# A change to a kernel

A Trainium2 kernel in Tile. Each change is traced through the code before it is run; then its result is given, and at the end why.

## The inputs

The reference program's inputs, by name, type and shape:

~~~text
x: float32 [32, 128, 128]
ctx_1024: float32 [32, 128, 128]
mask_BxS2_bf1: bool [32, 128]
mask_BxS_ik0: int32 [32, 128]
L0_xattn_Wq: float32 [128, 128]
L0_xattn_bq: float32 [128]
L0_xattn_Wk: float32 [128, 128]
L0_xattn_bk: float32 [128]
L0_xattn_Wv: float32 [128, 128]
L0_xattn_bv: float32 [128]
L0_xattn_Wo: float32 [128, 128]
L0_xattn_bo: float32 [128]
L0_ffn_w_gate: float32 [128, 8]
L0_ffn_w1: float32 [8, 128, 512]
L0_ffn_w2: float32 [8, 512, 128]
L1_xattn_Wq: float32 [128, 1024]
L1_xattn_Wkv: float32 [128, 2048]
L1_xattn_Wout: float32 [1024, 128]
L1_xattn_bout: float32 [128]
L1_ffn_w1: float32 [128, 512]
L1_ffn_b1: float32 [512]
L1_ffn_w2: float32 [512, 128]
L1_ffn_b2: float32 [128]
~~~

## The kernel

This version passes the check below. Parts that the changes do not touch are left out, as marked.

~~~python
import heapq
import math
from contextlib import ExitStack
from types import SimpleNamespace
import concourse.bass as bass
import concourse.tile as tile
from concourse import mybir
from concourse.masks import make_identity
from concourse._compat import with_exitstack
F16 = mybir.dt.float16
F32 = mybir.dt.float32
I32 = mybir.dt.int32
# ... lines 13 to 16 left out
PSUM = bass.MemoryType.PSUM
# ... lines 18 to 28 left out
):
# ... lines 30 to 33 left out
    H = 16
# ... lines 35 to 40 left out
    TS = 256
    TJ = TS // 128
# ... lines 43 to 47 left out
    const = ctx.enter_context(tc.tile_pool(name="const", bufs=1))
# ... lines 49 to 51 left out
    pools = {}
    def open_psum(stack, **banks):
        for k, n in banks.items():
            pools[k] = stack.enter_context(tc.tile_pool(name=f"ps_{k}", bufs=n, space=PSUM))
    def bank(kind, shape, name, dt=F32):
        return pools[kind].tile(shape, dt, tag=kind, name=name)
    xs = const.tile([128, NT, 128], F32, name="xs")
    xf = x.rearrange("b s d -> (b s) d").rearrange("(t p) d -> p t d", p=128)
    of = out.rearrange("b s d -> (b s) d").rearrange("(t p) d -> p t d", p=128)
    def load_x(g):
        nc.sync.dma_start(xs[:, 4 * g : 4 * g + 4, :], xf[:, 4 * g : 4 * g + 4, :])
    ident = const.tile([128, 128], F32, name="ident")
    make_identity(nc, ident)
    identh = const.tile([128, 128], F16, name="identh")
    nc.vector.tensor_copy(identh, ident)
    ones2 = const.tile([2, 512], F16, name="ones2")
    nc.gpsimd.memset(ones2, 1.0)
    mhalf = const.tile([128, 4], F32, name="mhalf")
# ... lines 70 to 75 stand in the diff
        n = 1
        for d in shape[1:]:
            n *= d
        if len(shape) == 3:
            hif, lof = hi.rearrange("p a b -> p (a b)"), lo.rearrange("p a b -> p (a b)")
        else:
            hif, lof = hi, lo
        w = min(n, 512)
        for i, c in enumerate(range(0, n, w)):
            st = {}
# ... lines 86 to 88 left out
            def high(c=c, st=st):
                nc.scalar.activation(hif[:, c : c + w], st["w"], AF.Copy, scale=WS)
            def low(c=c, st=st):
                nc.vector.scalar_tensor_tensor(
                    lof[:, c : c + w], st["w"], WS, hif[:, c : c + w], ALU.mult, ALU.subtract
                )
            flow.chain(
                pos + step * i, (SP, DMA, load), (ACT, acost(w) + 0.04, high), (DVE, vcost(w), low),
                gives=[gives], bank="stage",
            )
        return hi, lo
    def load_bias_rows(flow, pos, pool, stage, src, n, name, scale, gives):
        rows = pool.tile([2, n], F16, name=f"{name}_rows")
        st = {}
# ... lines 103 to 105 left out
        def high():
            nc.scalar.activation(rows[0:1, :], st["b"], AF.Copy, scale=scale)
        def low():
            st["l"] = stage.tile([1, n], F16, tag=f"blo{n}", name=f"blo_{name}", bufs=1)
            nc.vector.scalar_tensor_tensor(st["l"], st["b"], scale, rows[0:1, :], ALU.mult, ALU.subtract)
        def place():
            nc.sync.dma_start(rows[1:2, :], st["l"])
        flow.chain(pos, (SP, DMA, load), (ACT, 0.2, high), (DVE, 0.2, low), (SP, DMA, place), gives=[gives], bank="bias")
        return rows
    def mm3(o, a, b, first=True, last=True):
        ah, al = a
        bh, bl = b
        nc.tensor.matmul(o, ah, bl, start=first, stop=False)
        nc.tensor.matmul(o, ah, bh, start=False, stop=False)
        nc.tensor.matmul(o, al, bh, start=False, stop=last)
    def split(hi, lo, src, scale=1.0):
        nc.scalar.activation(hi, src, AF.Copy, scale=scale)
        if scale == 1.0:
            nc.vector.tensor_tensor(lo, src, hi, ALU.subtract)
        else:
            nc.vector.scalar_tensor_tensor(lo, src, scale, hi, ALU.mult, ALU.subtract)
    def layer_norm(t0, n, name, st, on_act, need):
# ... lines 128 to 132 left out
        def aggr(j):
            def f():
                if j == 0:
                    st["mv"] = pools["ln"].tile([128, n, 2], F32, tag=f"mv{n}{name}", name=f"mv_{name}_{t0}")
                nc.vector.bn_aggr(st["mv"][:, j, :], st.pop("b6"))
            return f
        def var():
            rstd = pools["ln"].tile([128, n], F32, tag=f"rstd{n}{name}", name=f"rs_{name}_{t0}")
# ... lines 141 to 144 left out
        def shift():
            nb = pools["ln"].tile([128, n], F32, tag=f"nb{n}{name}", name=f"nb_{name}_{t0}")
            nc.vector.scalar_tensor_tensor(nb, st["mv"][:, :, 0], -1.0, st["rstd"], ALU.mult, ALU.mult)
            st["nb"] = nb
        def norm(j):
            def f():
                if j == 0:
                    st["xn"] = pools["ln"].tile([128, max(n, 2), 128], F32, tag=f"xn{max(n, 2)}{name}", name=f"xn_{name}_{t0}")[:, :n, :]
                xn, src = st["xn"][:, j, :], xs[:, t0 + j, :]
                if on_act:
                    nc.scalar.activation(
                        xn, src, AF.Identity, bias=st["nb"][:, j : j + 1], scale=st["rstd"][:, j : j + 1]
                    )
                else:
                    nc.gpsimd.tensor_scalar(
                        xn, src, st["mv"][:, j, 0:1], st["rstd"][:, j : j + 1], ALU.subtract, ALU.mult
# ... lines 161 to 165 left out
        ops += [(DVE, 0.07, var), (POOL, 0.96 if n == 4 else 0.63, root)]
        if on_act:
            return ops + [(DVE, 0.07, shift)] + [(ACT, 0.39, norm(j)) for j in range(n)]
        return ops + [(POOL, 0.98, norm(j)) for j in range(n)]
    def flip(t0, n, name, st):
        def turn():
            p = bank("mm", [128, 512], f"lnps_{name}_{t0}")
            for j in range(n):
                nc.tensor.transpose(p[:, 128 * j : 128 * j + 128], st["xn"][:, j, :], ident)
            st["tp"] = p
        def hi():
            h = pools["ln"].tile([128, 128 * max(n, 2)], F16, tag=f"xnh{max(n, 2)}", name=f"xnh_{name}_{t0}")[:, : 128 * n]
            nc.scalar.copy(h, st["tp"][:, : 128 * n])
            st["xh"] = h
        def lo():
            l = pools["ln"].tile([128, 128 * max(n, 2)], F16, tag=f"xnl{max(n, 2)}", name=f"xnl_{name}_{t0}")[:, : 128 * n]
# ... lines 182 to 197 stand in the diff
            self.ops, self.free, self.when, self.left, self.n = [], {}, {}, {}, 0
        def chain(self, pos, *ops, needs=(), gives=(), bank=None):
            prev = None
            for i, (eng, cost, fn, *more) in enumerate(ops):
                last = i == len(ops) - 1
                cost, lag = cost if isinstance(cost, tuple) else (cost, 0.0)
                o = SimpleNamespace(
                    pos=pos + 1e-3 * i, seq=self.n, eng=eng, cost=cost, lag=lag, fn=fn, prev=prev, start=None,
                    needs=list(more[0]) if more else [], gives=list(more[1]) if len(more) > 1 else [],
                    take=bank if i == 0 else None, drop=bank if last else None,
                )
                self.n += 1
                if i == 0:
                    o.needs += list(needs)
                if last:
                    o.gives += list(gives)
                for k in o.gives:
# ... lines 215 to 221 stand in the diff
            after, wait = {}, {}
            def arm(o, t, src):
                o.at = max(o.at, t + (0.12 if src == o.eng else 0.2))
                o.deps -= 1
                if o.deps == 0:
                    ready[o.eng].append(o)
                    heapq.heappush(events, o.at)
            events = [0.0] + list(self.free.values())
            for o in todo:
                o.at, o.deps = 0.0, 1
                if o.prev is not None and o.prev.start is None:
                    o.deps += 1
                    after.setdefault(o.prev.seq, []).append(o)
                elif o.prev is not None:
                    o.at = max(o.at, o.prev.start + o.prev.cost + o.prev.lag)
                for k in o.needs:
# ... lines 238 to 240 left out
                    else:
                        o.at = max(o.at, self.when[k] + 0.2)
# ... lines 243 to 246 left out
            while len(placed) < len(todo):
                if not events:
                    stuck = [o for o in todo if o.start is None and o.deps == 0][:8] or [o for o in todo if o.start is None][:8]
                    raise RuntimeError(f"stuck: {[(o.pos, o.eng, o.fn.__qualname__, o.needs) for o in stuck]}")
                t = heapq.heappop(events)
                for d in [d for d in drops if d[0] <= t]:
                    drops.remove(d)
                    self.room[d[1]] += 1
                while front < len(todo) and todo[front].start is not None:
                    front += 1
                limit = todo[front].pos + window if front < len(todo) else 0.0
                for e, queue in ready.items():
                    if self.free.get(e, 0.0) > t:
                        continue
                    best = None
                    for o in queue:
                        if o.at <= t and o.pos <= limit and (o.take is None or self.room[o.take] > 0):
# ... lines 264 to 269 stand in the diff
                    o.start = t
                    if e == PE and t < cold:
                        o.cost *= 2
                    placed.append(o)
                    if o.take is not None:
                        self.room[o.take] -= 1
                    self.free[e] = t + o.cost
                    end = t + o.cost + o.lag
                    heapq.heappush(events, self.free[e])
                    heapq.heappush(events, t)
                    if o.drop is not None:
# ... lines 281 to 290 left out
            for end, kind in drops:
                self.room[kind] += 1
            for o in sorted(placed, key=lambda o: (o.start, o.seq)):
                o.fn()
# ... lines 295 to 311 left out
    def route_init():
        def offsets():
            nc.gpsimd.iota(iot, [[-1, E]], base=E, channel_multiplier=0, allow_small_or_imprecise_dtypes=True)
            nc.gpsimd.iota(eoff, [[REG, E]], base=0, channel_multiplier=0, allow_small_or_imprecise_dtypes=True)
            nc.gpsimd.tensor_copy(bcur, eoff)
        def ranks():
            nc.gpsimd.memset(ltri, 1.0)
            nc.gpsimd.affine_select(
                out=ltri, in_=ltri, pattern=[[1, 128]], compare_op=ALU.is_gt, fill=0.0, base=0, channel_multiplier=-1
# ... lines 321 to 338 left out
    def route(flow, pos, t0, n):
        st = {}
# ... lines 341 to 354 left out
        def top(k):
# ... lines 356 to 362 left out
            def first():
# ... lines 364 to 453 left out
    open_psum(psa, mm=3, sq=2, st=2, av=1)
    flow = Flow(mm=3, sq=2, st=2, av=1, stage=3, bias=1)
    with ExitStack() as c0:
        wp = c0.enter_context(tc.tile_pool(name="w0", bufs=1))
        pools["ln"] = c0.enter_context(tc.tile_pool(name="ln0", bufs=2))
        sp = c0.enter_context(tc.tile_pool(name="s0", bufs=2))
        pp = c0.enter_context(tc.tile_pool(name="p0", bufs=4))
# ... lines 461 to 630 left out
        def maxes(flow, pos, g):
# ... lines 632 to 653 left out
            def turn():
                st["psm"] = bank("mm", [32, 512], f"psm_{g}", F16)
                for j in range(4):
                    nc.tensor.transpose(
                        st["psm"][:, 128 * j : 128 * j + 128], st["mab"][:, j, :, :].rearrange("q h a -> q (h a)"), identh
                    )
# ... lines 660 to 681 left out
        def attend(flow, pos, g):
            state = {}
# ... lines 684 to 697 left out
            def values(j, p):
                def f():
# ... lines 700 to 702 left out
                    av = state["av"]
# ... lines 704 to 710 left out
            def keep(j):
                def f():
                    ot = sp.tile([128, 4, 128], F32, tag="ot", name=f"ot_{g}_{j}")
# ... lines 714 to 716 left out
            def turn1(j):
                def f():
                    ot = state.pop(("ot", j))
                    pst = bank("mm", [128, 4, 4, 32], f"pst_{g}_{j}")
# ... lines 721 to 730 left out
            def scale(j):
                def f():
                    on = sp.tile([128, 4, 4, 8], F32, tag="on", name=f"on_{g}_{j}")
# ... lines 734 to 739 left out
            def turn2(j):
                def f():
                    on = state.pop(("on", j))
                    pst = bank("mm", [128, 512], f"pst_{g}_{j}")
# ... lines 744 to 746 left out
            def o_hi(j):
                def f():
                    state[("oh", j)] = sp.tile([128, 128], F16, tag="oh", name=f"oh_{g}_{j}")
                    nc.scalar.copy(state[("oh", j)], state[("t", j)][:, :128])
                return f
            def o_lo(j):
                def f():
                    state[("ol", j)] = sp.tile([128, 128], F16, tag="ol", name=f"ol_{g}_{j}")
                    nc.vector.tensor_tensor(state[("ol", j)], state.pop(("t", j))[:, :128], state[("oh", j)], ALU.subtract)
                return f
            def o_proj(j):
                def f():
                    pso = bank("mm", [128, 512], f"pso_{g}_{j}")
# ... lines 760 to 763 left out
            def resid(j):
                def f():
                    xt = xs[:, 4 * g + j, :]
# ... lines 767 to 794 left out
        def wprep(e, half):
# ... lines 796 to 800 left out
            def high():
                st["wt"] = stage.tile([128, 2, 512], F16, tag="wt", name=f"wt_{e}_{half}", bufs=2)
                nc.scalar.activation(st["wt"][:, 0, :], st["w"], AF.Copy, scale=WS)
            def low():
# ... lines 805 to 835 left out
        first, second, spare = route_init()
        flow.chain(-2, first, second, spare, gives=["rinit"])
        flow.chain(40, (POOL, 1.0, map_init), gives=["minit"])
        for g in range(G):
            base = 16.0 * g
# ... lines 841 to 849 left out
            for half in range(2):
                load, high, low, store = wprep(g, half)
# ... lines 852 to 862 left out
        tiles = tl([128, E], F32, "tiles")
# ... lines 864 to 898 left out
        flow.chain(pos, (DVE, 0.07, ends), needs=[("cnt", NT), "rinit"], gives=["endi"])
# ... lines 900 to 920 left out
    def expert_tiles(flow, pos, mo, wrow, rowi):
        st = {}
        wbuf = [mo.tile([128, 4, 512], F16, name=f"wbuf_{i}", bufs=1) for i in range(NBW)]
        def xload(t):
            def f():
                v = nc.sync.value_load(rowi[0:1, t : t + 1], min_val=0, max_val=NROW - TS)
                xt = mo.tile([128, TJ, 128], F32, tag="xt", name=f"xt_{t}", bufs=4)
# ... lines 928 to 935 left out
        def turn(t):
            def mm():
                xt = st.pop(("x", t))
                p = bank("mm", [128, 512], f"psxt_{t}")
                for j in range(TJ):
                    nc.tensor.transpose(p[:, 128 * j : 128 * j + 128], xt[:, j, :], ident)
                st[("p", t)] = p
            def high():
                hi = mo.tile([128, TS], F16, tag="xth", name=f"xth_{t}", bufs=3)
                nc.scalar.copy(hi, st[("p", t)][:, :TS])
                st[("hi", t)] = hi
            def low():
                lo = mo.tile([128, TS], F16, tag="xtl", name=f"xtl_{t}", bufs=3)
                hi = st.pop(("hi", t))
                nc.vector.tensor_tensor(lo, st.pop(("p", t))[:, :TS], hi, ALU.subtract)
                st[("t", t)] = (hi, lo)
            return mm, high, low
        def hidden(t, half):
            fs = slice(2 * half, 2 * half + 2)
            def mm():
                wb = wbuf[t % NBW]
                if half == 0:
                    st[("h", t)] = (
                        mo.tile([128, 4, TS], F16, tag="hh", name=f"hh_{t}"),
                        mo.tile([128, 4, TS], F16, tag="hl", name=f"hl_{t}"),
                    )
                psh = bank("st", [128, 2, TS], f"psh_{t}_{half}")
                for i in range(2):
                    c = slice(128 * (2 * half + i), 128 * (2 * half + i) + 128)
                    mm3(psh[:, i, :], (wb[:, 0, c], wb[:, 1, c]), st[("t", t)])
                st[("ps", t, half)] = psh
            def high():
                nc.scalar.activation(st[("h", t)][0][:, fs, :], st[("ps", t, half)], AF.Relu)
            def low():
                hh, hl = st[("h", t)]
                nc.vector.scalar_tensor_tensor(
                    hl[:, fs, :], st.pop(("ps", t, half)), 0.0, hh[:, fs, :], ALU.max, ALU.subtract
                )
            return mm, high, low
        def outp(t, j):
            def f():
# ... lines 977 to 981 left out
                tok = slice(128 * j, 128 * j + 128)
                for f_ in range(4):
                    c = slice(128 * f_, 128 * f_ + 128)
                    mm3(psy[:, j, :], (hh[:, f_, tok], hl[:, f_, tok]), (wb[:, 2, c], wb[:, 3, c]), first=f_ == 0, last=f_ == 3)
            return f
        def result(t):
            st[("yo", t)] = mo.tile([128, TJ, 128], F32, tag="y", name=f"y_{t}", bufs=3)
            nc.scalar.activation(st[("yo", t)], st.pop(("y", t))[:, :TJ, :], AF.Copy, scale=IWS * IWS)
        def store(t):
            nc.sync.dma_start(yd[TS * t : TS * t + TS, :].rearrange("(a p) d -> p a d", p=128), st.pop(("yo", t)))
        for t in range(NTILE):
            b = pos + t
            flow.chain(
                b - 3.0, (SP, (0.85, 2.0), xload(t)), needs=["xd", "map"] + ([("xt2", t - 3)] if t >= 3 else []),
                gives=[("xl", t)],
            )
            flow.chain(
                b - 2.5, (SP, (0.85, 3.5), wload(t)), needs=["wd", "map"] + ([("yo", t - NBW)] if t >= NBW else []),
                gives=[("wl", t)],
            )
            m, h, l = turn(t)
            flow.chain(
                b - 1.2, (PE, 0.22, m), (ACT, acost(TS), h), (DVE, vcost(TS), l),
                needs=[("xl", t)] + ([("hid", t - 2)] if t >= 2 else []), gives=[("xt2", t)], bank="mm",
            )
            for half in range(2):
                m, h, l = hidden(t, half)
                flow.chain(
                    b + 0.3 * half, (PE, mcost(6, TS), m, [], [("hid", t)]), (ACT, acost(512), h), (DVE, vcost(512), l),
                    needs=[("xt2", t), ("wl", t)] + ([("yo", t - 2)] if t >= 2 else []), gives=[("hh", t)], bank="st",
                )
            flow.chain(
                b + 1.05, (PE, mcost(12, 128), outp(t, 0)), (PE, mcost(12, 128), outp(t, 1), [], [("yo", t)]),
                (ACT, acost(256), lambda t=t: result(t)), needs=[("hh", t)], gives=[("yr", t)], bank="sq",
            )
            flow.chain(b + 1.4, (SP, DMA, lambda t=t: store(t)), needs=[("yr", t)], gives=["yd"])
# ... lines 1018 to 1024 stand in the diff
        xp = c0.enter_context(tc.tile_pool(name="x1", bufs=2))
        vp = c0.enter_context(tc.tile_pool(name="v1", bufs=1))
        c1 = c0.enter_context(ExitStack())
        pools["ln"] = c1.enter_context(tc.tile_pool(name="lnr", bufs=2))
        mo = c1.enter_context(tc.tile_pool(name="mo", bufs=2))
        stage = c1.enter_context(tc.tile_pool(name="stage1", bufs=2))
        for i in range(2):
            route(flow, MB - 20 + 3 * i, NT - 4 + 2 * i, 2)
        wrow, rowi = tile_map(flow, MB - 10)
        flow.room["stage"] = 2
# ... lines 1035 to 1038 left out
        L1["o"] = load_split(flow, MB + 13, wp, stage, wout1, [128, 8, 128], "wout1", "wo1", step=1.0)
        L1["w1"] = load_split(flow, MB + 16, wp, stage, w1f, [128, 512], "w1f", "wf")
        L1["w2"] = load_split(flow, MB + 17, wp, stage, w2f, [128, 4, 128], "w2f", "wf")
        L1["bo"] = load_bias_rows(flow, MB + 18, wp, stage, bout1, 128, "bout1", WS, "wo1")
        L1["b2"] = load_bias_rows(flow, MB + 19, wp, stage, b2f, 128, "b2f", WS * WS, "wf")
        L1["b1"] = wp.tile([128, 4], F32, name="b1c")
        flow.chain(
            MB + 20, (SP, DMA, lambda: nc.sync.dma_start(L1["b1"], b1f)),
# ... lines 1047 to 1050 left out
        hot = wp.tile([65, H, 128], F16, name="hot1")
        negk = wp.tile([65, 128], F16, name="negk")
        mrow = [wp.tile([65, HT], F16, name=f"mrow1_{i}") for i in range(2)]
        vaug = [
            (vp.tile([128, H, 65], F16, name=f"vh1_{i}"), vp.tile([128, H, 64], F16, name=f"vl1_{i}")) for i in range(NV)
# ... lines 1056 to 1059 left out
        hotf = wp.tile([65, H], F32, name="hotf1")
        def setup_rows():
            nc.gpsimd.memset(hotf, 0.0)
            for b in (0, 32):
                nc.gpsimd.affine_select(
                    out=hotf, in_=hotf, pattern=[[-1, H]], compare_op=ALU.not_equal,
                    fill=-1.0, base=-b, channel_multiplier=1,
# ... lines 1067 to 1071 left out
        def setup_hot():
            nc.vector.tensor_copy(hot, hotf.unsqueeze(2).to_broadcast([65, H, 128]))
        flow.chain(MB - 7, (POOL, 1.5, setup_v), gives=["vone"])
        flow.chain(MB + 3, (POOL, 1.5, setup_rows), (DVE, 1.2, setup_hot), gives=["rows1"])
        kq, cxs = {}, {}
        def ctx_units(h):
# ... lines 1078 to 1084 left out
            def high():
# ... lines 1086 to 1088 left out
            def low():
# ... lines 1090 to 1096 left out
        def k_units(h):
            st = {}
            def unit(cp):
                c2 = slice(2 * cp, 2 * cp + 2)
                def mm():
                    if cp == 0:
                        kq[("k", h)] = kvp.tile([128, 2, 8, HT], F16, tag="k2", name=f"k2_{h}", bufs=NK)
                    if ("kl", cp // 2) not in st:
                        st[("kl", cp // 2)] = xp.tile([128, 4, HT], F16, tag="klt", name=f"klt_{h}_{cp}")
                    p = bank("mm", [128, 2, HT], f"psk1_{h}_{cp}")
                    for i in range(2):
                        mm3(p[:, i, :], col(Wk, 2 * cp + i), cxs[h])
                    st[cp] = p
                def high():
                    nc.scalar.activation(kq[("k", h)][:, 0, c2, :], st[cp], AF.Copy, scale=IWS)
                def low():
# ... lines 1113 to 1118 left out
            def stack(half):
                cc = slice(4 * half, 4 * half + 4)
# ... lines 1121 to 1129 left out
        def q_units(h, st):
            def unit(cp):
                a = 2 * (cp % 2)
                def mm():
                    if cp == 0:
                        kq[("q", h)] = pools["q"].tile([128, 2, 8, HT], F16, tag="q2", name=f"q2_{h}")
                        kq[("ql", h)] = pools["q"].tile([128, 8, HT], F16, tag="ql", name=f"ql1_{h}")
                    if ("n", cp // 2) not in st:
                        st[("n", cp // 2)] = xp.tile([128, 4, HT], F16, tag="qn", name=f"qn_{h}_{cp}")
                    p = bank("mm", [128, 2, HT], f"psq1_{h}_{cp}")
                    for i in range(2):
                        mm3(p[:, i, :], col(L1["q"], 2 * cp + i), st["xt"])
                    st[cp] = p
                def high():
                    qn = st[("n", cp // 2)]
                    nc.scalar.activation(qn[:, a : a + 2, :], st[cp], AF.Copy, scale=IWS * 0.125)
                def low():
# ... lines 1147 to 1161 left out
        def combine(t):
# ... lines 1163 to 1172 left out
            def add(k):
                def f():
                    xt = xs[:, t, :]
# ... lines 1176 to 1178 left out
        def maxes(h, parts):
            st = {}
            def unit(j, p):
                par = p % 2
                def mm():
                    if not st:
                        st["m"] = xp.tile([128, 2, H], F32, tag="m", name=f"m1_{h}")
                    k2, q2 = kq[("k", h)], kq[("q", h)]
                    tok = slice(128 * j, 128 * j + 128)
                    sq = bank("sq", [128, 4, 128], f"sq1_{h}_{j}_{p}")
                    for r in range(4):
                        c = 4 * (p // 2) + r
                        nc.tensor.matmul(sq[:, r, :], q2[:, par, c, tok], k2[:, par, c, tok], start=True, stop=True)
                    st[(j, p)] = sq
# ... lines 1193 to 1197 left out
            def rows(j0, n):
# ... lines 1199 to 1202 left out
                def turn():
                    psm = bank("mm", [16, 512], f"psm1_{h}_{j0}")
                    for j in range(n):
                        nc.tensor.transpose(psm[:, 128 * j : 128 * j + 128], st["m"][:, j0 + j, :], ident)
                    st["ps"] = psm
                def high():
                    nc.scalar.copy(mrow[h % 2][0:16, tok], st["ps"][:, : 128 * n])
                def low():
                    mr = mrow[h % 2]
                    nc.vector.tensor_tensor(mr[32:48, tok], st.pop("ps")[:, : 128 * n], mr[0:16, tok], ALU.subtract)
                return less, turn, high, low
            return {(j, p): unit(j, p) for j in range(2) for p in range(4)}, [rows(j0, n) for j0, n in parts]
        def v_unit(t, c):
            st = {}
            def mm():
                p = bank("mm", [128, 512], f"psv1_{t}_{c}")
                mm3(p, col(cxs[t // 2], t % 2), col(Wv, c, 512))
                st["p"] = p.rearrange("p (h d) -> p h d", d=64)
            def high():
                nc.scalar.activation(vaug[t % NV][0][:, 8 * c : 8 * c + 8, 0:64], st["p"], AF.Copy, scale=IWS)
            def low():
                vh, vl = vaug[t % NV]
                nc.vector.scalar_tensor_tensor(
                    vl[:, 8 * c : 8 * c + 8, :], st.pop("p"), IWS, vh[:, 8 * c : 8 * c + 8, 0:64], ALU.mult, ALU.subtract
                )
            return mm, high, low
        state = {}
        def scores(t, p):
            h, j = t // 2, t % 2
            st = {}
            def mm():
                mr = mrow[h % 2]
                k2, q2, ql = kq[("k", h)], kq[("q", h)], kq[("ql", h)]
                tok = slice(128 * j, 128 * j + 128)
                par = p % 2
                rows = slice(64 * par, 64 * par + 64)
                s = bank("st", [128, 4, 128], f"st1_{t}_{p}")
                for i in range(4):
                    c = 4 * (p // 2) + i
                    hd = 2 * c + par
                    o = s[:, i, :]
                    nc.tensor.matmul(o, k2[rows, par, c, tok], ql[rows, c, tok], start=True, stop=False)
                    nc.tensor.matmul(o, k2[:, par, c, tok], q2[:, par, c, tok], start=False, stop=False)
                    nc.tensor.matmul(o, negk[64:65, :], mr[64:65, tok], start=False, stop=False)
                    nc.tensor.matmul(o, hot[:, hd, :], mr[:, tok], start=False, stop=True)
                st["s"] = s
            def high():
                st["h"] = pp.tile([128, 4, 128], F16, tag="ph", name=f"ph1_{t}_{p}")
                nc.scalar.activation(st["h"], st["s"], AF.Exp)
            def full():
# ... lines 1253 to 1259 stand in the diff
        def values(t, p):
# ... lines 1261 to 1268 stand in the diff
                for i in range(4):
                    hd = 2 * (4 * (p // 2) + i) + par
                    nc.tensor.matmul(av[:, i, :], ph[:, i, :], vh[:, hd, :], start=True, stop=False)
                    nc.tensor.matmul(av[:, i, 0:64], ph[:, i, :], vl[:, hd, :], start=False, stop=False)
                    nc.tensor.matmul(av[:, i, :], pl[:, i, :], vh[:, hd, :], start=False, stop=True)
                st["av"] = av
            def recip():
                st["rd"] = sp.tile([128, 4], F32, tag="rd", name=f"rd1_{t}_{p}")
# ... lines 1277 to 1318 stand in the diff
            def resid():
                xt = xs[:, t, :]
                nc.vector.scalar_tensor_tensor(xt, st.pop("p")[:, :128], IWS, xt, ALU.mult, ALU.add)
            return [mm(0), mm(1)], resid
        def ffn(t0, n):
# ... lines 1324 to 1330 stand in the diff
                    if fp == 0:
                        st["h"] = (
                            sp.tile([128, 4, HT], F16, tag="fh", name=f"fh_{t0}", bufs=1)[:, :, :w],
                            sp.tile([128, 4, HT], F16, tag="fl", name=f"fl_{t0}", bufs=1)[:, :, :w],
                        )
                    psh = bank("mm", [128, 2, w], f"psf_{t0}_{fp}")
                    for i in range(2):
                        mm3(psh[:, i, :], col(L1["w1"], 2 * fp + i), st["xt"])
                    st[("p", fp)] = psh
                def high():
                    for i in range(2):
                        f = 2 * fp + i
                        nc.scalar.activation(
                            st["h"][0][:, f, :], st[("p", fp)][:, i, :], AF.Relu, bias=L1["b1"][:, f : f + 1]
                        )
                def full():
                    st[("f", fp)] = sp.tile([128, 2, HT], F32, tag="ff", name=f"ff_{t0}_{fp}")[:, :, :w]
                    for i in range(2):
                        f = 2 * fp + i
                        nc.vector.tensor_scalar(
                            st[("f", fp)][:, i, :], st[("p", fp)][:, i, :], L1["b1"][:, f : f + 1], 0.0, ALU.add, ALU.max
                        )
                def low():
                    hh, hl = st["h"]
                    nc.gpsimd.tensor_tensor(hl[:, fs, :], st.pop(("f", fp)), hh[:, fs, :], ALU.subtract)
                return mm, high, full, low
            def u_y(j):
                def f():
# ... lines 1359 to 1363 left out
                    for k in range(4):
                        a = (hh[:, k, 128 * j : 128 * j + 128], hl[:, k, 128 * j : 128 * j + 128])
                        mm3(o, a, (w2[0][:, k, :], w2[1][:, k, :]), first=k == 0, last=False)
                    nc.tensor.matmul(o, ones2[:, :128], L1["b2"], start=False, stop=True)
                return f
            def total():
                st["yo"] = sp.tile([128, 2, 128], F32, tag="yo", name=f"yo_{t0}", bufs=1)[:, :n, :]
# ... lines 1371 to 1375 left out
            return norm, flips, [u_h(0), u_h(1)], [u_y(j) for j in range(n)], total, store
        def lay(pos, unit, costs, **kw):
            flow.chain(pos, *[(e, c, f) for (e, c), f in zip(costs, unit)], **kw)
        PROJ = ((PE, mcost(6, 256)), (ACT, acost(512)), (DVE, vcost(512)))
        def past(key, i, d):
            return [(key, i - d)] if i >= d else []
        def ctx_work(h, pos):
            load, high, low, _, _ = ctx_units(h)
# ... lines 1384 to 1389 left out
            for cp, unit in enumerate(units):
                m, hi, lo = unit
# ... lines 1392 to 1396 left out
            for half, (odd, cross, even) in enumerate(stacks):
                flow.chain(
                    pos + 2 * half + 1.5, (SP, DMA, odd), needs=[("ku", h, half)], gives=[("kodd", h, half), ("k2", h)]
                )
                flow.chain(pos + 2 * half + 1.5, (SP, DMA, cross), needs=[("ku", h, half)], gives=[("kst", 2 * h + half), ("k2", h)])
                flow.chain(
                    pos + 2 * half + 1.6, (SP, DMA, even), needs=[("kodd", h, half)], gives=[("kst", 2 * h + half), ("k2", h)]
                )
        def v_work(t, pos):
            for c in range(2):
                m, hi, lo = v_unit(t, c)
                flow.chain(
                    pos + c, (PE, mcost(3, 512), m, [], [("vp1", t // 2)]), (ACT, acost(512), hi), (DVE, vcost(512), lo),
                    needs=[("cx1", t // 2), "wv1", "vone"] + past("val1", t, NV), gives=[("v1", t)], bank="mm",
# ... lines 1411 to 1416 left out
        with tc.manual_schedule():
            flow.run(400)
        c1.close()
        psa.close()
        open_psum(c0, mm=4, sq=1, st=2, av=1)
        flow.room.update(mm=4, sq=1, st=2, av=1)
        pools["ln"] = c0.enter_context(tc.tile_pool(name="ln1", bufs=2))
        pools["q"] = c0.enter_context(tc.tile_pool(name="q1", bufs=3))
        sp = c0.enter_context(tc.tile_pool(name="s1", bufs=2))
        pp = c0.enter_context(tc.tile_pool(name="p1", bufs=4))
        for h in range(HG):
            base = LB + 8.0 * h
            if h >= NK:
                ctx_work(h, base - 17.4)
            _, _, _, load_mask, masks = ctx_units(h)
            flow.chain(base - 8, (SP, DMA, load_mask), (DVE, 0.2, masks), needs=["rows1"] + past("sc1", h, 2), gives=[("mask", h)])
            for i in range(2):
                t = 2 * h + i
                gathers, adds = combine(t)
                for k in range(2):
                    n = 2 * t + k
                    flow.chain(
                        base - 26 + n - 4 * h, (POOL, (1.04, 1.6), gathers[k]), needs=["yd", "ypos"] + past("ya", n, 4),
                        gives=[("yg", n)],
                    )
                    flow.chain(
                        base - 22 + n - 4 * h, (DVE, 0.27, adds[k]), needs=[("yg", n), "gate"] + ([("ya", n - 1)] if k else []),
                        gives=[("ya", n), ("x2", t)],
                    )
            st = {}
# ... lines 1447 to 1453 stand in the diff
                flow.chain(
                    base - 13.9 + cp, (PE, mcost(6, 256), m, [], [("qp", h)]), (ACT, acost(512), hi, [], [("qh", h, cp // 2)]),
                    (DVE, vcost(512), lo), needs=[("xt1", h), "wq1"] + past("sc1", h, 3) + past("qst", 2 * h + cp // 2, 2),
                    gives=[("ql1", h), ("qst", 2 * h + cp // 2)], bank="mm",
                )
            for half in range(2):
                flow.chain(
                    base - 12.4 + 2 * half, *[(SP, (0.63, 2.0 if i == 3 else 0.0), f) for i, f in enumerate(stacks[half])],
                    needs=[("qh", h, half)], gives=[("q2", h), ("qst", 2 * h + half)],
# ... lines 1463 to 1468 left out
            for i, (j, p) in enumerate(order):
                lay(
                    base - 8.9 + i, units[(j, p)], ((PE, mcost(4, 128)), (DVE, vcost(512))), needs=[("k2", h), ("q2", h)],
                    gives=[("m1", h, j if h == 0 else 0)], bank="sq",
                )
            for i, (less, turn, high, low) in enumerate(rows):
                w = 128 * (3 - len(rows))
                flow.chain(base - 1.4, (DVE, 0.1, less), needs=[("m1", h, i)], gives=[("ml", h, i)])
                lay(
                    base - 1.3, (turn, high, low), ((PE, 0.1 * (3 - len(rows))), (ACT, acost(w)), (DVE, vcost(w))),
                    needs=[("ml", h, i), "rows1"] + past("sc1", h, 2), gives=[("mr", h, i)], bank="mm",
                )
            for i in range(2):
                t = 2 * h + i
                b = base + 4 * i
                if t >= NV:
                    v_work(t, b - 3.5)
                for p in range(4):
                    n = 4 * t + p
                    m, high, full, low = scores(t, p)
                    flow.chain(
                        b + p, (PE, mcost(16, 128), m, [], [("sc1", h)]), (ACT, acost(512), high, past("va1", n, 4)),
                        (ACT, acost(512), full, past("pl", n, 3), [("s1", n)]), bank="st",
                        needs=[("mr", h, i if h == 0 else 0), ("mask", h), ("ql1", h), ("k2", h), ("q2", h)],
                    )
                    flow.chain(b + p + 0.2, (POOL, 1.11, low), needs=[("s1", n)], gives=[("pl", n)])
# ... lines 1495 to 1523 stand in the diff
                    flow.chain(e + 4.6 + 0.5 * fp, (POOL, 0.05 + 0.00207 * 2 * w, low), needs=[("ff", t0, fp)], gives=[("fh", t0)])
                flow.chain(
                    e + 6, *[(PE, mcost(13, 128), y, [], [("fy", h)]) for y in ys], (DVE, vcost(w), total),
                    needs=[("fh", t0)], gives=[("fo", t0)], bank="mm",
                )
                flow.chain(e + 6.5, (SP, DMA, store), needs=[("fo", t0)], gives=["out"])
        with tc.manual_schedule():
            flow.run(100)
_OUTS = [((32, 128, 128), "float32")]
# ... lines 1533 to 1580 left out
~~~

## The check

Each version is built for the chip and then run in the instruction-level simulator with its race detector on. The run must end, and the outputs must be finite and agree with the reference within bounds. A version can fail by a data race, a semaphore race, a deadlock, NaN or inf, wrong values, a read of memory that it has not written, or a refusal by the build. The simulator fills memory that was never written with NaN and refuses most reads of bytes that still belong to an earlier tile. Tile gives a tile its slot at its first write; tiles of one tag take their slots in the order in which the code first writes them, while other ready work may be reordered; a deadlock over slots is found when the kernel is built. The race detector takes semaphore waits and drains, with what follows from them, as order. Queue order serves between TensorE's matmuls and transposes, except in the row-tile case below; on another engine it does not order a compute instruction's write after an earlier compute instruction's read, whatever the distance. It also counts as data races, when nothing orders them, two engines on one PSUM bank and 32-partition quadrant, reads included; two matmuls from different row tiles of one tiling mode into one bank and quadrant; and two Pool instructions in which different Q7 cores both read or both write the same 16 partitions, the cores being counted from each operand's start partition. A wait on an engine's compute instruction covers its earlier compute instructions. Most reads of SBUF or PSUM bytes last written under another tensor's name are refused, padding included.

## Change 1, to the kernel above

~~~diff
--- before.py
+++ after.py
@@ -70,6 +70,15 @@
     nc.gpsimd.memset(mhalf, -0.5)
     warm = const.tile([128, 1], F32, name="warm")
     nc.scalar.activation(warm, mhalf[:, 0:1], AF.Exp)
+    PE, ACT, DVE, POOL, SP = "PE", "ACT", "DVE", "POOL", "SP"
+    DMA = (0.63, 2.0)
+    TDMA = (0.63, 2.6)
+    def acost(n):
+        return 0.05 + 0.00084 * n
+    def vcost(n):
+        return 0.06 + 0.00106 * n
+    def mcost(n, cols):
+        return n * (0.003 + cols / 2400.0)
     def load_split(flow, pos, pool, stage, src, shape, name, gives, bufs=2, step=0.0):
         hi = pool.tile(shape, F16, name=f"{name}_hi")
         lo = pool.tile(shape, F16, name=f"{name}_lo")
@@ -182,16 +191,21 @@
             nc.vector.tensor_tensor(l, st["tp"][:, : 128 * n], st["xh"], ALU.subtract)
             st["xt"] = (st["xh"], l)
         return (PE, 0.107 * n, turn), (ACT, acost(128 * n), hi), (DVE, vcost(128 * n), lo)
+    LOW = {"DVE": (DVE, vcost, "vector"), "POOL": (POOL, lambda n: 0.05 + 0.00207 * n, "gpsimd")}
+    def flip_dma(t0, n, name, st, low_on):
+        eng, cost, queue = LOW[low_on]
+        def hi():
+            st["xc"] = pools["ln"].tile([128, 4, 128], F16, tag=f"xc{name}", name=f"xc_{name}_{t0}", bufs=1)[:, : 2 * n, :]
+            nc.scalar.copy(st["xc"][:, :n, :], st["xn"])
+        def lo():
+            getattr(nc, queue).tensor_tensor(st["xc"][:, n:, :], st["xn"], st["xc"][:, :n, :], ALU.subtract)
+        def turn():
+            t = pools["ln"].tile([128, 4, 128], F16, tag=f"xct{name}", name=f"xct_{name}_{t0}", bufs=1)[:, : 2 * n, :]
+            nc.sync.dma_start_transpose(t, st["xc"].rearrange("p a d -> p (a d)"))
+            st["xt"] = (t[:, :n, :].rearrange("p a t -> p (a t)"), t[:, n:, :].rearrange("p a t -> p (a t)"))
+        return (ACT, acost(128 * n) + 0.04, hi), (eng, cost(128 * n), lo), (SP, TDMA, turn)
     def col(p, j, w=128):
         return p[0][:, w * j : w * j + w], p[1][:, w * j : w * j + w]
-    PE, ACT, DVE, POOL, SP = "PE", "ACT", "DVE", "POOL", "SP"
-    DMA = (0.63, 2.0)
-    def acost(n):
-        return 0.05 + 0.00084 * n
-    def vcost(n):
-        return 0.06 + 0.00106 * n
-    def mcost(n, cols):
-        return n * (0.003 + cols / 2400.0)
     class Flow:
         def __init__(self, **room):
             self.room = room
@@ -215,7 +229,7 @@
                     self.left[k] = self.left.get(k, 0) + 1
                 self.ops.append(o)
                 prev = o
-        def run(self, window, cold=0.0):
+        def run(self, window, cold=0.0, yields=(20.0, 0.3)):
             todo = sorted(self.ops, key=lambda o: (o.pos, o.seq))
             self.ops, front = [], 0
             ready = {e: [] for e in (PE, ACT, DVE, POOL, SP)}
@@ -264,6 +278,12 @@
                             if best is None or (o.pos, o.seq) < (best.pos, best.seq):
                                 best = o
                     if best is None:
+                        continue
+                    if any(
+                        t < o.at < t + min(best.cost, yields[1]) and o.pos + yields[0] < best.pos
+                        and (o.take is None or self.room[o.take] > 0)
+                        for o in queue
+                    ):
                         continue
                     o = best
                     queue.remove(o)
@@ -1018,7 +1038,9 @@
     HG = 2 * G
     HT = 256
     MB, LB = 200.0, 400.0
-    L1_ACT, FFN_ACT = False, False
+    L1_ACT, FFN_ACT = True, True
+    O_LOW, X_LOW = "POOL", "POOL"
+    FIN = 8.0
     with ExitStack() as c0:
         wp = c0.enter_context(tc.tile_pool(name="w1", bufs=1))
         kvp = c0.enter_context(tc.tile_pool(name="kv1", bufs=3))
@@ -1253,7 +1275,7 @@
                 st["f"] = pp.tile([128, 4, 128], F32, tag="pf", name=f"pf1_{t}_{p}", bufs=3)
                 nc.scalar.activation(st["f"], st.pop("s"), AF.Exp)
             def low():
-                pl = pp.tile([128, 4, 128], F16, tag="pl", name=f"pl1_{t}_{p}")
+                pl = pp.tile([128, 4, 128], F16, tag="pl", name=f"pl1_{t}_{p}", bufs=3)
                 nc.gpsimd.tensor_tensor(pl, st.pop("f"), st["h"], ALU.subtract)
                 state[("p", t, p)] = (st.pop("h"), pl)
             return mm, high, full, low
@@ -1261,8 +1283,8 @@
             par = p % 2
             st = {}
             def mm():
-                if p == 0:
-                    state[("on", t)] = sp.tile([128, H, 64], F32, tag="on", name=f"on1_{t}")
+                if p % 2 == 0:
+                    state[("on", t, p // 2)] = sp.tile([128, 8, 64], F32, tag="on", name=f"on1_{t}_{p}")
                 vh, vl = vaug[t % NV]
                 ph, pl = state.pop(("p", t, p))
                 av = bank("av", [128, 4, 65], f"av1_{t}_{p}")
@@ -1277,42 +1299,37 @@
                 nc.vector.reciprocal(st["rd"], st["av"][:, :, 64])
             def scale():
                 nc.vector.tensor_tensor(
-                    state[("on", t)][:, 8 * (p // 2) + par : 8 * (p // 2) + 8 : 2, :], st.pop("av")[:, :, 0:64],
+                    state[("on", t, p // 2)][:, par:8:2, :], st.pop("av")[:, :, 0:64],
                     st.pop("rd").unsqueeze(2).to_broadcast([128, 4, 64]), ALU.mult,
                 )
             return mm, recip, scale
         def turn_o(t, c):
             st = {}
-            c4 = slice(4 * c, 4 * c + 4)
-            def mm():
-                onf = state[("on", t)].rearrange("p h d -> p (h d)")
-                if c == 0:
-                    state[("o", t)] = (
-                        sp.tile([128, 8, 128], F16, tag="oh", name=f"o1h_{t}"),
-                        sp.tile([128, 8, 128], F16, tag="ol", name=f"o1l_{t}"),
-                    )
-                pst = bank("mm", [128, 4, 128], f"pst1_{t}_{c}")
-                for i in range(4):
-                    cc = 4 * c + i
-                    nc.tensor.transpose(pst[:, i, :], onf[:, 128 * cc : 128 * cc + 128], ident)
-                st["p"] = pst
+            eng, cost, queue = LOW[O_LOW]
             def high():
-                nc.scalar.copy(state[("o", t)][0][:, c4, :], st["p"])
+                st["c"] = sp.tile([128, 2, 512], F16, tag="oc", name=f"oc1_{t}_{c}")
+                nc.scalar.copy(st["c"][:, 0, :], state[("on", t, c)].rearrange("p h d -> p (h d)"))
             def low():
-                oh, ol = state[("o", t)]
-                nc.vector.tensor_tensor(ol[:, c4, :], st.pop("p"), oh[:, c4, :], ALU.subtract)
-            return mm, high, low
+                on = state[("on", t, c)].rearrange("p h d -> p (h d)")
+                getattr(nc, queue).tensor_tensor(st["c"][:, 1, :], on, st["c"][:, 0, :], ALU.subtract)
+            def turn():
+                ot = sp.tile([128, 2, 4, 128], F16, tag="ot1", name=f"ot1_{t}_{c}", bufs=4)
+                nc.sync.dma_start_transpose(
+                    ot.rearrange("p a c q -> p (a c) q"), st["c"].rearrange("p a d -> p (a d)")
+                )
+                state[("o", t, c)] = ot
+            return (ACT, acost(512) + 0.04, high), (eng, cost(512), low), (SP, TDMA, turn)
         def finish(t):
             st = {}
             def mm(c):
                 def f():
-                    oh, ol = state[("o", t)]
+                    ot = state.pop(("o", t, c))
                     wo = L1["o"]
                     if c == 0:
                         st["p"] = bank("mm", [128, 512], f"pso1_{t}")
                     pso = st["p"][:, :128]
                     for k in range(4 * c, 4 * c + 4):
-                        mm3(pso, (oh[:, k, :], ol[:, k, :]), (wo[0][:, k, :], wo[1][:, k, :]), first=k == 0, last=False)
+                        mm3(pso, (ot[:, 0, k - 4 * c, :], ot[:, 1, k - 4 * c, :]), (wo[0][:, k, :], wo[1][:, k, :]), first=k == 0, last=False)
                     if c == 1:
                         nc.tensor.matmul(pso, ones2[:, :128], L1["bo"], start=False, stop=True)
                 return f
@@ -1324,7 +1341,7 @@
             st = {}
             w = 128 * n
             norm = layer_norm(t0, n, "ffn", st, FFN_ACT, "x3")
-            flips = flip(t0, n, "ffn", st)
+            flips = flip_dma(t0, n, "ffn", st, X_LOW)
             def u_h(fp):
                 fs = slice(2 * fp, 2 * fp + 2)
                 def mm():
@@ -1447,7 +1464,7 @@
             flow.chain(
                 base - 19.4, *layer_norm(2 * h, 2, "l1", st, h < 3 or L1_ACT, "x2"), needs=past("xt1", h, 2), gives=[("xn1", h)]
             )
-            flow.chain(base - 15.4, *flip(2 * h, 2, "l1", st), needs=[("xn1", h)] + past("qp", h, 2), gives=[("xt1", h)], bank="mm")
+            flow.chain(base - 15.4, *flip_dma(2 * h, 2, "l1", st, X_LOW), needs=[("xn1", h)] + past("qp", h, 1) + past("xt1", h, 1), gives=[("xt1", h)])
             units, stacks = q_units(h, st)
             for cp, unit in enumerate(units):
                 m, hi, lo = unit
@@ -1495,29 +1512,32 @@
                     m, recip, scale = values(t, p)
                     flow.chain(
                         b + p + 1.5, (PE, mcost(12, 65), m, [], [("va1", n), ("val1", t)]), (DVE, 0.1, recip), (DVE, 0.34, scale),
-                        needs=[("pl", n), ("v1", t)] + past("to", t, 2), gives=[("on1", t, p // 2)], bank="av",
+                        needs=[("pl", n), ("v1", t)] + past("to", 2 * t + p // 2, 2), gives=[("on1", t, p // 2)], bank="av",
                     )
                 for c in range(2):
-                    m, high, low = turn_o(t, c)
+                    n = 2 * t + c
+                    high, low, turn = turn_o(t, c)
+                    (eng, cost, fn) = low
                     flow.chain(
-                        b + 3.2 + 2 * c, (PE, 0.43, m, [], [("to", t)]), (ACT, acost(512), high), (DVE, vcost(512), low),
-                        needs=[("on1", t, c)] + past("fin", t, 2), gives=[("o1", t, c)], bank="mm",
+                        b + 3.2 + 2 * c, high, (eng, cost, fn, [], [("to", n)]), turn,
+                        needs=[("on1", t, c)] + past("o1", n, 2) + past("fin", n, 4), gives=[("o1", n)],
                     )
                 mms, resid = finish(t)
                 flow.chain(
-                    b + 6.2, (PE, mcost(12, 128), mms[0], [("o1", t, 0)]), (PE, mcost(13, 128), mms[1], [], [("fin", t)]),
-                    (DVE, 0.2, resid), needs=[("o1", t, 1), "wo1"], gives=[("x3", t)], bank="mm",
+                    b + FIN, (PE, mcost(12, 128), mms[0], [("o1", 2 * t)], [("fin", 2 * t)]), (PE, mcost(13, 128), mms[1], [], [("fin", 2 * t + 1)]),
+                    (DVE, 0.2, resid), needs=[("o1", 2 * t + 1), "wo1"], gives=[("x3", t)], bank="mm",
                 )
             for t0, n in ((2 * h, 2),) if h < HG - 1 else ((2 * h, 1), (2 * h + 1, 1)):
                 norm, flips, hs, ys, total, store = ffn(t0, n)
                 e = base + (11 if n == 2 else 7 + 4 * (t0 % 2))
                 w = 128 * n
                 flow.chain(e, *norm, needs=[("xtf", t0 - (3 if t0 % 2 else 4))] if t0 >= 4 else [], gives=[("xnf", t0)])
-                flow.chain(e + 2.5, *flips, needs=[("xnf", t0)], gives=[("xtf", t0)], bank="mm")
+                u = h + t0 % 2
+                flow.chain(e + 2.5, *flips, needs=[("xnf", t0)] + past("uh", u, 1), gives=[("xtf", t0)])
                 for fp, unit in enumerate(hs):
                     m, high, full, low = unit
                     flow.chain(
-                        e + 4 + 0.5 * fp, (PE, mcost(6, w), m), (ACT, 2 * acost(w) + 0.2, high), (DVE, 2 * vcost(w), full),
+                        e + 4 + 0.5 * fp, (PE, mcost(6, w), m, [], [("uh", u)]), (ACT, 2 * acost(w) + 0.2, high), (DVE, 2 * vcost(w), full),
                         needs=[("xtf", t0), "wf"] + (past("fy", h, 1) if n == 2 else [("fy", h - 1)]),
                         gives=[("ff", t0, fp)], bank="mm",
                     )
~~~

### Trace

1. Hunks in order.
   - Hunk 1: engine names and cost functions move above `load_split`; `TDMA` is new.
   - Hunk 2: `LOW` and `flip_dma` are new, with fp16 tags `xc{name}` and `xct{name}`, bufs=1.
   - Hunks 3-4: `Flow.run` gains `yields` and a rule that may hold an engine idle.
   - Hunk 5: `L1_ACT`, `FFN_ACT` become True; `O_LOW`, `X_LOW`, `FIN` are new.
   - Hunk 6: tag `pl` goes to bufs=3.
   - Hunk 7: `on` becomes one [128, 8, 64] tile per half; `turn_o` uses a DMA transpose through `oc` (2 slots) and `ot1` (4 slots); `finish` reads `ot1`.
   - Hunks 8-10: the FFN and l1 flips become `flip_dma`; keys `to`, `fin` become per half; `uh` is new.

2. Names. `LOW` reads `DVE`, `vcost`, `POOL`, now set earlier in the same function. `turn_o` returns (engine, cost, function) tuples. The caller unpacks the middle one and adds `[], [("to", n)]`, matching `more[0]` and `more[1]` in `chain`. Chains without `bank` leave `take` and `drop` at None. This closes.

3. Does the yield rule stall `Flow.run` for ever? An engine skips `best` only if a queued `o` has `t < o.at < t + 0.3`, a `pos` over 20 lower, and room. `arm` pushes `o.at` on `events` when `o` joins a queue, so the loop returns at `o.at`. There `o.pos < best.pos <= limit`, so `o` is eligible. Emission order may move, but declared `needs` still hold.

4. Transpose legality. The source is fp16 SBUF, [128, 256·n] or [128, 1024]; the destination is SBUF with 128 partitions; the issuer is `nc.sync`. The Trainium skill's DMA page asks for HWDGE, 2-byte data, an SBUF destination and a partition count divisible by 16: all met. That page also warns that transposes from two streams corrupt each other. All printed ones are on SP, one stream.

5. Transpose indices. For n=2, `xc` is [128, 4, 128], high parts in 0:2 and low in 2:4. Block a transposed gives t[d, a, tok], so `t[:, :n, :]` flattened is [d, 256], as the old `flip` gave. For n=1 only blocks 0 and 1 are sliced, written and read, so no unwritten block is touched. For `oc`, columns are a·512 + kk·128 + d; `ot[:, 0, k - 4*c, :]` is chunk kk of half c. For k=5, c=1, kk=1: heads 10 and 11, matching `wo[0][:, 5, :]`.

6. `on` halves. The head is hd = 2(4(p//2)+i)+par, so within the half it is 2i+par, and `par:8:2` names four heads. For p=3: 1, 3, 5, 7 of half 1. p=2 and p=3 together write all eight before `("on1", t, 1)` is met, since both chains give that key. Could p=3 run `scale` before p=2 makes the tile? The bank `av` has one room, the PE picks the lowest position, and `pl` of p=2 comes earlier on Pool (its `full` precedes on ACT by position). No printed need delays p=2 more than p=3.

7. Slots of `on`, `oc`, `ot1`. With n=2t+c: `on` n needs `to` n-2, given by the low part, after the ACT read in the same chain; two slots suffice. `oc` n needs `o1` n-2, given after the DMA that last reads `oc` n-2. `ot1` n needs `fin` n-4, given by the matmul reading `ot1` n-4. First trips n=0,1 have no needs; at n=4, `fin` 0 is the c=0 matmul of t=0. The last trip is alike. Every releaser is emitted before the new writer.

8. Slots of `xc` and `xct`. For l1, h needs `qp` h-1, whose count includes all four PE projection chains, and `xt1` h-1, given after the DMA. So both single buffers are free in emission order. For FFN, u = h + t0 % 2: the last two tiles have u = HG-1 and HG, needing `uh` HG-2 and HG-1. Each `uh` counts both `u_h` matmuls, the only printed readers of `st["xt"]`. The `xn` slots wait on `xtf` of two turns earlier, now given after both of its reads.

9. `pl` with three slots: could this deadlock? `low` n writes the slot of n-3, last read by values n-3. `high` n waits only for `("va1", n - 4)`, and `low` only for `s1`, so no key forces values n-3 first. If `low` n were emitted earlier, Pool would stall until that matmul. A cycle would need values n-3 to wait on a Pool instruction after `low` n. Its operands are `pl` n-3 (done), `ph`, V, and the `av` slot freed by `scale` n-4. `scale` n-4 needs `on` space from a `to` emitted before va1 n-4, hence before `low` n on Pool. So values n-3 itself closes no cycle. What remains includes a PE instruction ahead of values n-3, or a DVE instruction ahead of `scale` n-4, that needs a later Pool one.

10. How near is that order? Values n-3 has position b+p-1.5, `low` n b+p+0.2. Pool spends 1.11 on each `low`, plus 1.11 per half in `turn_o`, so three lows span over 3.3 units while a values chain costs about 1.3 with lags. The matmul is normally emitted well before. The new `to` need for values p=2c points to `turn_o` (t-1, c) at b+2c-0.8, ahead of `low` at b+2c+3.2. This remains a residual risk, not a shown failure.

11. Engines. Pool `tensor_tensor` reads fp32 and fp16 SBUF and writes fp16 SBUF; `on`, `xn` are SBUF, so Pool never meets PSUM. All start at partition 0, so the Q7 cores work on their own partitions. ACT `norm` with `bias=nb` is reached through `shift` on DVE, which precedes it in the chain. `finish` holds one `mm` bank, with start only at k=0 and the bias matmul last; both matmul groups need their `o1`.

12. Space. Dropped: `oh`/`ol` 8192, half of `on` 4096, one `pl` 1024, `xnh`/`xnl` 2048: 15360 bytes. Added: `oc` 4096, `ot1` 8192, `xc`/`xct` for two names 4096: 16384, plus small `nb` tiles. Growth is about 1 KiB per partition; the total cannot be formed because other tiles are left out.

13. Weighing. No certain fault was found. The possible ones are a space refusal from about 1 KiB of growth, and a slot stall on `pl`. The riskiest new access is the transpose into single-slot `xct`; `past("qp", h, 1)` and `past("uh", u, 1)` close it. The forecast is a pass.

Verdict before the run: it passes the check (chance of passing: 73 in 100).

### Result

The version passed the check.

## Why change 1 passed

A near version deadlocked:

~~~text
DeadlockException: Deadlock detected!
Tile xct_ffn_0_9978 (needed by I-9979, InstDmaTransposeAnt from kernel.py::204) is waiting for a slot of tag 'xct' of pool 'ln1' (bufs=2); all of that tag's slots are held by xct_l1_10_9904, xct_l1_8_9220.
If the tiles on a line above must be live at the same time, raise bufs= for their tag or give some of them another tag.
  line 1590, in kernel: with _tile.TileContext(nc, schedule_with_timeline_sim=True) as tc:
~~~

From that version to this one (the hunks that bear on the fault; 2 others are left out):

~~~diff
--- before.py
+++ after.py
@@ -196,10 +196,10 @@
         eng, cost, queue = LOW[low_on]
         def hi():
-            st["xc"] = pools["ln"].tile([128, 4, 128], F16, tag="xc", name=f"xc_{name}_{t0}")[:, : 2 * n, :]
+            st["xc"] = pools["ln"].tile([128, 4, 128], F16, tag=f"xc{name}", name=f"xc_{name}_{t0}", bufs=1)[:, : 2 * n, :]
             nc.scalar.copy(st["xc"][:, :n, :], st["xn"])
         def lo():
             getattr(nc, queue).tensor_tensor(st["xc"][:, n:, :], st["xn"], st["xc"][:, :n, :], ALU.subtract)
         def turn():
-            t = pools["ln"].tile([128, 4, 128], F16, tag="xct", name=f"xct_{name}_{t0}")[:, : 2 * n, :]
+            t = pools["ln"].tile([128, 4, 128], F16, tag=f"xct{name}", name=f"xct_{name}_{t0}", bufs=1)[:, : 2 * n, :]
             nc.sync.dma_start_transpose(t, st["xc"].rearrange("p a d -> p (a d)"))
             st["xt"] = (t[:, :n, :].rearrange("p a t -> p (a t)"), t[:, n:, :].rearrange("p a t -> p (a t)"))
@@ -1459,5 +1465,5 @@
                 base - 19.4, *layer_norm(2 * h, 2, "l1", st, h < 3 or L1_ACT, "x2"), needs=past("xt1", h, 2), gives=[("xn1", h)]
             )
-            flow.chain(base - 15.4, *flip_dma(2 * h, 2, "l1", st, X_LOW), needs=[("xn1", h)] + past("qp", h, 2), gives=[("xt1", h)])
+            flow.chain(base - 15.4, *flip_dma(2 * h, 2, "l1", st, X_LOW), needs=[("xn1", h)] + past("qp", h, 1) + past("xt1", h, 1), gives=[("xt1", h)])
             units, stacks = q_units(h, st)
             for cp, unit in enumerate(units):
@@ -1527,9 +1533,10 @@
                 w = 128 * n
                 flow.chain(e, *norm, needs=[("xtf", t0 - (3 if t0 % 2 else 4))] if t0 >= 4 else [], gives=[("xnf", t0)])
-                flow.chain(e + 2.5, *flips, needs=[("xnf", t0)], gives=[("xtf", t0)])
+                u = h + t0 % 2
+                flow.chain(e + 2.5, *flips, needs=[("xnf", t0)] + past("uh", u, 1), gives=[("xtf", t0)])
                 for fp, unit in enumerate(hs):
                     m, high, full, low = unit
                     flow.chain(
-                        e + 4 + 0.5 * fp, (PE, mcost(6, w), m), (ACT, 2 * acost(w) + 0.2, high), (DVE, 2 * vcost(w), full),
+                        e + 4 + 0.5 * fp, (PE, mcost(6, w), m, [], [("uh", u)]), (ACT, 2 * acost(w) + 0.2, high), (DVE, 2 * vcost(w), full),
                         needs=[("xtf", t0), "wf"] + (past("fy", h, 1) if n == 2 else [("fy", h - 1)]),
                         gives=[("ff", t0, fp)], bank="mm",
~~~

The fault lay in the slots of the transposed tile, `xct`, which the l1 norm and the FFN norm shared. In the near version both used `tag="xct"`, and the message prints `bufs=2`. Beyond its own `("xn1", h)`, the l1 flip waited only for `past("qp", h, 2)`, so h=4 and h=5 could both be live: `xct_l1_8_9220` and `xct_l1_10_9904`. The FFN flip had no key for a slot, and `xct_ffn_0_9978` asked for a third. Its transpose is an `nc.sync` instruction. Likely, the projections that would free `xct_l1_8_9220` needed work queued behind it; the message names only holders and waiter.

This version gives each norm its own tag, `tag=f"xct{name}"` with `bufs=1`. It also makes the writer follow the readers: `past("qp", h, 1)` places the l1 flip after the previous h's projection matmuls, and `past("uh", u, 1)` places the FFN flip after the previous `u_h` matmuls, which give `("uh", u)`. `past("xt1", h, 1)` does the same for the source tile `xc`, whose last reader is the transpose.

The rule that a tile needs a free slot at its first write, and that a slot cycle is found at build, comes from the check's text and the message. The `yields` edit is not needed for this explanation; its separate effect is not run.

On a chip. No chip run of this version is shown, and a pass in the simulator leaves that open.

The trace in hindsight. Step 8 decided it: it matched the single-slot `xct` tag of each norm with the key given by its last readers. Step 12 separated the tags "for two names", but the trace never asked what one shared tag would do.

Step 1 is false in its numbering: "Hunks 8-10" for the flips and keys are hunks 9-11, and `turn_o` and `finish`, put under "Hunk 7", stand in hunk 8; the diff has 11 hunks. Step 12's sums recount to 15360 and 16384 bytes.

The pass settles the open doubts on space and on the `pl` slots for this build. Step 10's timing was an estimate, and step 8's count of four projections rests partly on the left-out return of `q_units`.

To carry over. When a hand-ordered schedule moves a tile to a pool tag with few slots, check for every user of that tag that a declared need places the new first write after the emission of the last reader of the slot's old tile.
